# A change to a kernel

A Trainium2 kernel in Tile. Each change is traced through the code before it is run; then its result is given, and at the end why.

## The inputs

The reference program's inputs, by name, type and shape:

~~~text
L0_attn_hidden_states: float32 [1, 1024, 512]
L0_attn_wq: float32 [512, 6144]
L0_attn_wkv: float32 [512, 8256]
L0_attn_wo: float32 [4096, 512]
L0_ffn_W_gate: float32 [512, 8]
L0_ffn_b_gate: float32 [8]
L0_ffn_W_e: float32 [8, 512, 512]
L0_ffn_b_e: float32 [8, 512]
L1_attn_in_proj_w: float32 [10304, 512]
L1_attn_conv_weight: float32 [6144, 4]
L1_attn_conv_bias: float32 [6144]
L1_attn_dt_bias: float32 [64]
L1_attn_A_log: float32 [64]
L1_attn_D: float32 [64]
L1_attn_norm_weight: float32 [4096]
L1_attn_out_proj_w: float32 [512, 4096]
L1_ffn_W_up: float32 [512, 512]
L1_ffn_gate_w: float32 [4, 512]
L1_ffn_expert_bias: float32 [4]
L1_ffn_lora_A: float32 [4, 8, 512]
L1_ffn_lora_B: float32 [4, 512, 8]
~~~

## The kernel

This version passes the check below.

~~~python
from contextlib import ExitStack
import concourse.bass as bass
import concourse.tile as tile
from concourse import mybir
from concourse.masks import (
    make_causal_mask,
    make_identity,
    make_lower_triangular,
    make_upper_triangular,
)
from concourse._compat import with_exitstack
F32 = mybir.dt.float32
AF = mybir.ActivationFunctionType
ALU = mybir.AluOpType
AX = mybir.AxisListType
PSUM = bass.MemoryType.PSUM
P = 128
S = 1024
D = 512
NT = S // P
KT = D // P
EPS = 1e-5
AH = 32
ADN = 128
ADQ = 192
HG = 4
NE = 8
NE1 = 4
RANK = 8
MH = 64
MP = 64
MN = 128
MG = 8
MI = MH * MP
HPG = MH // MG
NCH = S // P
@with_exitstack
def macaron_kernel(
    ctx: ExitStack,
    tc: tile.TileContext,
    x_in: bass.AP,
    wq: bass.AP,
    wkv: bass.AP,
    wo: bass.AP,
    w_gate: bass.AP,
    b_gate: bass.AP,
    w_e: bass.AP,
    b_e: bass.AP,
    in_wt: bass.AP,
    conv_p: bass.AP,
    dt_bias: bass.AP,
    a_log: bass.AP,
    d_skip: bass.AP,
    norm_w: bass.AP,
    out_wt: bass.AP,
    up_wt: bass.AP,
    lora_gate_t: bass.AP,
    exp_bias: bass.AP,
    lora_b: bass.AP,
    out: bass.AP,
):
    nc = tc.nc
    const = ctx.enter_context(tc.tile_pool(name="const", bufs=1))
    wpool = ctx.enter_context(tc.tile_pool(name="wpool", bufs=4))
    lnp = ctx.enter_context(tc.tile_pool(name="lnp", bufs=2))
    pbig = ctx.enter_context(tc.tile_pool(name="pbig", bufs=2, space=PSUM))
    psml = ctx.enter_context(tc.tile_pool(name="psml", bufs=4, space=PSUM))
    x = const.tile([P, NT, D], F32, tag="x", name="x")
    hT = const.tile([P, KT, S], F32, tag="hT", name="hT")
    x_src = x_in.rearrange("(t p) d -> p t d", p=P)
    for t in range(NT):
        nc.sync.dma_start(x[:, t, :], x_src[:, t, :])
    ident = const.tile([P, P], F32, tag="ident", name="ident")
    make_identity(nc, ident)
    neg_half = const.tile([P, 1], F32, tag="neg_half", name="neg_half")
    nc.gpsimd.memset(neg_half, -0.5)
    upper = const.tile([P, P], F32, tag="upper", name="upper")
    make_upper_triangular(nc, upper, val=1.0, diag=True)
    after = const.tile([P, P], F32, tag="after", name="after")
    make_lower_triangular(nc, after, val=1.0, diag=False)
    ones = const.tile([P, P], F32, tag="ones", name="ones")
    nc.gpsimd.memset(ones, 1.0)
    causal = const.tile([P, P], F32, tag="causal", name="causal")
    make_causal_mask(nc, causal, mask_val=-1e30)
    rank8 = const.tile([P, NE], F32, tag="rank8", name="rank8")
    for e in range(NE):
        nc.gpsimd.memset(rank8[:, e : e + 1], float(NE - e))
    gate_w = const.tile([P, KT, NE], F32, tag="gate_w", name="gate_w")
    nc.scalar.dma_start(gate_w, w_gate.rearrange("(k p) e -> p k e", p=P))
    gate_b = const.tile([P, NE], F32, tag="gate_b", name="gate_b")
    nc.scalar.dma_start(gate_b, b_gate.partition_broadcast(P))
    lg_w = const.tile([P, KT, NE1 * RANK + NE1], F32, tag="lg_w", name="lg_w")
    nc.scalar.dma_start(lg_w, lora_gate_t.rearrange("(k p) c -> p k c", p=P))
    lb_w = const.tile([NE1 * RANK, D], F32, tag="lb_w", name="lb_w")
    nc.scalar.dma_start(lb_w, lora_b)
    ebias = const.tile([P, NE1], F32, tag="ebias", name="ebias")
    nc.scalar.dma_start(ebias, exp_bias.partition_broadcast(P))
    def weights(src, name):
        w = wpool.tile([P, KT, D], F32, tag="w", name=name)
        nc.sync.dma_start(w, src.rearrange("(k p) c -> p k c", p=P))
        return w
    def rsqrt(dst, src, scale, eps, n):
        nc.vector.tensor_scalar(dst, src, scale, eps, ALU.mult, ALU.add)
        nc.gpsimd.tensor_tensor(dst, dst, neg_half.to_broadcast([P, n]), ALU.pow)
    def transposes(src, n):
        ps = psml.tile([P, 512], F32, tag="ps", name="ps_tr")
        for i in range(n):
            nc.tensor.transpose(ps[:, i * P : (i + 1) * P], src(i), ident)
        return ps
    def layernorm():
        for t in range(NT):
            st = lnp.tile([P, 6], F32, tag="st", name="ln_st")
            nc.vector.bn_stats(st, x[:, t, :])
            mv = lnp.tile([P, 2], F32, tag="mv", name="ln_mv")
            nc.vector.bn_aggr(mv, st)
            rs = lnp.tile([P, 1], F32, tag="rs", name="ln_rs")
            rsqrt(rs, mv[:, 1:2], 1.0, EPS, 1)
            xn = lnp.tile([P, D], F32, tag="xn", name="ln_xn")
            nc.vector.tensor_scalar(xn, x[:, t, :], mv[:, 0:1], rs, ALU.subtract, ALU.mult)
            ps = transposes(lambda i: xn[:, i * P : (i + 1) * P], KT)
            nc.scalar.copy(
                hT[:, :, t * P : (t + 1) * P], ps.rearrange("p (k c) -> p k c", k=KT)
            )
    def first_of_max(pool, lg, n, tag):
        rk = rank8[:, NE - n : NE].unsqueeze(1).to_broadcast([P, NT, n])
        m = pool.tile([P, NT], F32, tag=f"{tag}m", name=f"{tag}_m")
        nc.vector.tensor_reduce(m, lg, AX.X, ALU.max)
        eq = pool.tile([P, NT, n], F32, tag=f"{tag}eq", name=f"{tag}_eq")
        nc.vector.tensor_tensor(
            eq, lg, m.unsqueeze(2).to_broadcast([P, NT, n]), ALU.is_equal
        )
        nc.vector.tensor_tensor(eq, eq, rk, ALU.mult)
        first = pool.tile([P, NT], F32, tag=f"{tag}f", name=f"{tag}_f")
        nc.vector.tensor_reduce(first, eq, AX.X, ALU.max)
        sel = pool.tile([P, NT, n], F32, tag=f"{tag}sel", name=f"{tag}_sel")
        nc.vector.tensor_tensor(
            sel, rk, first.unsqueeze(2).to_broadcast([P, NT, n]), ALU.is_equal
        )
        return sel
    def project(ps, cols, w, c0, n, t0):
        for k in range(KT):
            nc.tensor.matmul(
                ps[:, cols : cols + n],
                lhsT=w[:, k, c0 : c0 + P],
                rhs=hT[:, k, t0 : t0 + n],
                start=(k == 0),
                stop=(k == KT - 1),
            )
    def tokens_times(ps, t, w, n, last=True):
        for k in range(KT):
            nc.tensor.matmul(
                ps[:, :n],
                lhsT=hT[:, k, t * P : (t + 1) * P],
                rhs=w[:, k, :n],
                start=(k == 0),
                stop=(last and k == KT - 1),
            )
    def expert_ffn(tag):
        layernorm()
        with tc.tile_pool(name=f"{tag}r", bufs=1) as rp, tc.tile_pool(
            name=f"{tag}w", bufs=3
        ) as wk:
            lg = rp.tile([P, NT, NE], F32, tag="lg", name="lg")
            for t in range(NT):
                ps = psml.tile([P, 512], F32, tag="ps", name="ps_gate")
                tokens_times(ps, t, gate_w, NE)
                nc.vector.tensor_tensor(lg[:, t, :], ps[:, :NE], gate_b, ALU.add)
            sel1 = first_of_max(rp, lg, NE, "a")
            rest = rp.tile([P, NT, NE], F32, tag="rest", name="rest")
            nc.vector.scalar_tensor_tensor(rest, sel1, -3e38, lg, ALU.mult, ALU.add)
            sel2 = first_of_max(rp, rest, NE, "b")
            coef = rp.tile([P, NT, NE], F32, tag="coef", name="coef")
            nc.vector.tensor_tensor(coef, sel1, sel2, ALU.add)
            nc.vector.tensor_scalar(coef, coef, 0.25, None, ALU.mult)
            for e in range(NE):
                w = weights(w_e[e], "w_e")
                be = wk.tile([P, D], F32, tag="be", name="be")
                nc.sync.dma_start(be, b_e[e].partition_broadcast(P))
                for t in range(NT):
                    ps = psml.tile([P, 512], F32, tag="ps", name="ps_e")
                    tokens_times(ps, t, w, D)
                    y = wk.tile([P, D], F32, tag="y", name="y_e")
                    nc.vector.tensor_tensor(y, ps, be, ALU.add)
                    nc.scalar.activation(y, y, AF.Relu, scale=coef[:, t, e : e + 1])
                    nc.gpsimd.tensor_tensor(x[:, t, :], x[:, t, :], y, ALU.add)
    def lora_ffn(tag, store):
        layernorm()
        nz = NE1 * RANK
        with tc.tile_pool(name=f"{tag}r", bufs=1) as rp, tc.tile_pool(
            name=f"{tag}w", bufs=3
        ) as wk:
            w = weights(up_wt, "w_up")
            zl = rp.tile([P, NT, nz + NE1], F32, tag="zl", name="zl")
            for t in range(NT):
                ps = psml.tile([P, 512], F32, tag="ps", name="ps_z")
                tokens_times(ps, t, lg_w, nz + NE1)
                nc.scalar.copy(zl[:, t, :], ps[:, : nz + NE1])
            lg = rp.tile([P, NT, NE1], F32, tag="lg", name="lg1")
            nc.vector.tensor_tensor(
                lg, zl[:, :, nz:], ebias.unsqueeze(1).to_broadcast([P, NT, NE1]), ALU.add
            )
            sel = first_of_max(rp, lg, NE1, "a")
            zm = rp.tile([P, NT, NE1, RANK], F32, tag="zm", name="zm")
            nc.vector.tensor_tensor(
                zm,
                zl[:, :, :nz].rearrange("p t (e r) -> p t e r", r=RANK),
                sel.unsqueeze(3).to_broadcast([P, NT, NE1, RANK]),
                ALU.mult,
            )
            def finish(t, ps):
                pz = psml.tile([P, 512], F32, tag="ps", name="ps_zt")
                nc.tensor.transpose(
                    pz[:nz, :P], zm[:, t, :, :].rearrange("p e r -> p (e r)"), ident
                )
                zt = wk.tile([nz, P], F32, tag="zt", name="zt")
                nc.vector.tensor_copy(zt, pz[:nz, :P])
                nc.tensor.matmul(ps, lhsT=zt, rhs=lb_w, start=False, stop=True)
                nc.vector.scalar_tensor_tensor(
                    x[:, t, :], ps, 0.5, x[:, t, :], ALU.mult, ALU.add
                )
                if store:
                    nc.sync.dma_start(out[t * P : (t + 1) * P, :], x[:, t, :])
            pending = []
            for t in range(NT):
                ps = psml.tile([P, 512], F32, tag="ps", name="ps_up")
                tokens_times(ps, t, w, D, last=False)
                pending.append((t, ps))
                if len(pending) > 2:
                    finish(*pending.pop(0))
            for item in pending:
                finish(*item)
    def attention():
        layernorm()
        scale = float(ADQ) ** -0.5
        wq_h = wq.rearrange("(k p) (h c) -> p k h c", p=P, c=ADQ)
        with tc.tile_pool(name="a_v", bufs=2) as vp, tc.tile_pool(
            name="a_qk", bufs=2
        ) as qkp, tc.tile_pool(name="a_p", bufs=3) as pp, tc.tile_pool(
            name="a_pt", bufs=2
        ) as ptp, tc.tile_pool(name="a_o", bufs=5) as op, tc.tile_pool(
            name="a_s", bufs=6
        ) as sp:
            state = {"pending": []}
            def scores(qT, kT, qt):
                n = (qt + 1) * P
                ps = pbig.tile([P, S], F32, tag="pb", name="ps_s")
                for j in range(0, n, 512):
                    m = min(512, n - j)
                    nc.tensor.matmul(
                        ps[:, j : j + m],
                        lhsT=qT[:, qt * P : (qt + 1) * P],
                        rhs=kT[:, j : j + m],
                        start=True,
                        stop=True,
                    )
                nc.vector.tensor_tensor(
                    ps[:, n - P : n], ps[:, n - P : n], causal, ALU.add
                )
                nm = sp.tile([P, 1], F32, tag="nm", name="nm")
                nc.vector.tensor_reduce(nm, ps[:, :n], AX.X, ALU.max, negate=True)
                pr = pp.tile([P, S], F32, tag="pr", name="pr")
                sm = sp.tile([P, 1], F32, tag="sm", name="sm")
                nc.scalar.activation(pr[:, :n], ps[:, :n], AF.Exp, bias=nm, accum_out=sm)
                nc.vector.reciprocal(sm, sm)
                nc.vector.tensor_scalar(pr[:, :n], pr[:, :n], sm, None, ALU.mult)
                return pr
            def values(v, hh, pT, oT, qg):
                ps = psml.tile([P, 512], F32, tag="ps", name="ps_o")
                last = 4 * qg + 3
                for kb in range(last + 1):
                    lo = max(0, kb * P - qg * 512)
                    nc.tensor.matmul(
                        ps[:, lo:512],
                        lhsT=v[:, kb, hh * P : (hh + 1) * P],
                        rhs=pT[:, kb, lo:512],
                        start=(kb == 0),
                        stop=(kb == last),
                    )
                nc.vector.tensor_copy(oT[:, qg * 512 : (qg + 1) * 512], ps)
            def attend(pr, qt, v, hh, pT, oT, after_head):
                c = (qt % 4) * P
                for j in range(0, qt + 1, 4):
                    nb = min(4, qt + 1 - j)
                    ps = transposes(
                        lambda i: pr[:, (j + i) * P : (j + i + 1) * P], nb
                    )
                    dst = pT[:, j : j + nb, c : c + P]
                    src = ps[:, : nb * P].rearrange("p (b c) -> p b c", c=P)
                    if (qt + j // 4) % 2 == 0:
                        nc.vector.tensor_copy(dst, src)
                    else:
                        nc.scalar.copy(dst, src)
                if qt % 4 == 3:
                    values(v, hh, pT, oT, qt // 4)
                if after_head is not None:
                    after_head()
            def flush(depth):
                while len(state["pending"]) > depth:
                    attend(*state["pending"].pop(0))
            def project_out(w, heads):
                for t in range(NT):
                    ps = psml.tile([P, 512], F32, tag="ps", name="ps_wo")
                    for hh in range(HG):
                        nc.tensor.matmul(
                            ps,
                            lhsT=heads[hh][:, t * P : (t + 1) * P],
                            rhs=w[:, hh, :],
                            start=(hh == 0),
                            stop=(hh == HG - 1),
                        )
                    nc.vector.tensor_tensor(x[:, t, :], x[:, t, :], ps, ALU.add)
            for g in range(AH // HG):
                c0 = g * HG * ADN
                wv = weights(wkv[:, AH * ADN + c0 : AH * ADN + c0 + 512], "w_v")
                wqg = wpool.tile([P, KT, D], F32, tag="w", name="w_q")
                for k in range(KT):
                    nc.sync.dma_start(
                        wqg[:, k, :].rearrange("p (h c) -> p h c", c=ADN),
                        wq_h[:, k, g * HG : (g + 1) * HG, :ADN],
                    )
                wkg = weights(wkv[:, c0 : c0 + 512], "w_k")
                wog = weights(wo[c0 : c0 + 512, :], "w_o")
                v = vp.tile([P, NT, 512], F32, tag="v", name="v")
                for t in range(NT):
                    ps = psml.tile([P, 512], F32, tag="ps", name="ps_v")
                    tokens_times(ps, t, wv, 512)
                    nc.scalar.copy(v[:, t, :], ps)
                heads = []
                for hh in range(HG):
                    qT = qkp.tile([P, S], F32, tag="qT", name="qT")
                    kT = qkp.tile([P, S], F32, tag="kT", name="kT")
                    for w, dst, mul in ((wqg, qT, scale), (wkg, kT, None)):
                        ps = pbig.tile([P, S], F32, tag="pb", name="ps_qk")
                        for half in range(2):
                            project(ps, half * 512, w, hh * P, 512, half * 512)
                        if mul is None:
                            nc.vector.tensor_copy(dst, ps)
                        else:
                            nc.scalar.activation(dst, ps, AF.Copy, scale=mul)
                    oT = op.tile([P, S], F32, tag="oT", name="oT")
                    heads.append(oT)
                    pT = None
                    for qt in range(NT):
                        if qt % 4 == 0:
                            pT = ptp.tile([P, NT, 512], F32, tag="pT", name="pT")
                        pr = scores(qT, kT, qt)
                        done = None
                        if hh == HG - 1 and qt == NT - 1:
                            done = lambda w=wog, hs=heads: project_out(w, hs)
                        state["pending"].append((pr, qt, v, hh, pT, oT, done))
                        flush(1)
            flush(0)
    def mamba():
        layernorm()
        with ExitStack() as ms:
            mc = ms.enter_context(tc.tile_pool(name="m_c", bufs=1))
            conv = mc.tile([P, (MI + 2 * MG * MN) // P, 5], F32, tag="conv", name="conv")
            nc.scalar.dma_start(conv, conv_p)
            dsk = mc.tile([P, MH], F32, tag="dsk", name="dsk")
            nc.scalar.dma_start(dsk, d_skip.partition_broadcast(P))
            dtp = mc.tile([P, NCH, MH], F32, tag="dtp", name="dtp")
            ecum = mc.tile([P, NCH, MH], F32, tag="ecum", name="ecum")
            erev = mc.tile([P, NCH, MH], F32, tag="erev", name="erev")
            etot = mc.tile([P, NCH, MH], F32, tag="etot", name="etot")
            dta = mc.tile([P, NCH, MH], F32, tag="dta", name="dta")
            with tc.tile_pool(name="m_dt", bufs=1) as dp:
                w_dt = dp.tile([P, KT, MH], F32, tag="w_dt", name="w_dt")
                nc.scalar.dma_start(
                    w_dt,
                    in_wt[:, 2 * MI + 2 * MG * MN :].rearrange("(k p) h -> p k h", p=P),
                )
                dtb = dp.tile([P, MH], F32, tag="dtb", name="dtb")
                nc.scalar.dma_start(dtb, dt_bias.partition_broadcast(P))
                av = dp.tile([P, MH], F32, tag="av", name="av")
                nc.scalar.dma_start(av, a_log.partition_broadcast(P))
                nc.scalar.activation(av, av, AF.Exp)
                nc.vector.tensor_scalar(av, av, -1.0, None, ALU.mult)
                full = [P, NCH, MH]
                z = dp.tile(full, F32, tag="z", name="dt_z")
                for c in range(NCH):
                    ps = psml.tile([P, 512], F32, tag="ps", name="ps_dt")
                    tokens_times(ps, c, w_dt, MH)
                    nc.vector.tensor_tensor(z[:, c, :], ps[:, :MH], dtb, ALU.add)
                ez = dp.tile(full, F32, tag="ez", name="dt_e")
                nc.vector.scalar_tensor_tensor(ez, z, -1.0, z, ALU.mult, ALU.min)
                nc.scalar.activation(ez, ez, AF.Exp)
                u = dp.tile(full, F32, tag="u", name="dt_u")
                nc.vector.tensor_scalar(u, ez, 1.0, None, ALU.add)
                lnu = dp.tile(full, F32, tag="lnu", name="dt_ln")
                nc.scalar.activation(lnu, u, AF.Ln)
                nc.vector.tensor_scalar(u, u, -1.0, None, ALU.add)
                flat = dp.tile(full, F32, tag="flat", name="dt_flat")
                nc.vector.tensor_scalar(flat, u, 0.0, None, ALU.is_equal)
                nc.vector.tensor_tensor(lnu, lnu, flat, ALU.add)
                nc.vector.tensor_tensor(u, u, flat, ALU.add)
                nc.vector.reciprocal(u, u)
                nc.vector.tensor_tensor(lnu, lnu, u, ALU.mult)
                nc.vector.tensor_tensor(lnu, lnu, ez, ALU.mult)
                nc.vector.scalar_tensor_tensor(dtp, z, 0.0, lnu, ALU.max, ALU.add)
                nc.vector.tensor_tensor(
                    dta, dtp, av.unsqueeze(1).to_broadcast(full), ALU.mult
                )
                nc.vector.tensor_scalar(dta, dta, -1e30, None, ALU.max)
                for lhs, dst in ((upper, ecum), (after, erev), (ones, etot)):
                    ps = psml.tile([P, 512], F32, tag="ps", name="ps_cum")
                    nc.tensor.matmul(
                        ps,
                        lhsT=lhs,
                        rhs=dta.rearrange("p c h -> p (c h)"),
                        start=True,
                        stop=True,
                    )
                    nc.scalar.activation(
                        dst.rearrange("p c h -> p (c h)"), ps, AF.Exp
                    )
            bcp = ms.enter_context(tc.tile_pool(name="m_bc", bufs=2))
            bp = ms.enter_context(tc.tile_pool(name="m_b", bufs=1))
            xtp = ms.enter_context(tc.tile_pool(name="m_xt", bufs=10))
            sgp = ms.enter_context(tc.tile_pool(name="m_sg", bufs=9))
            w2 = ms.enter_context(tc.tile_pool(name="m_w2", bufs=2))
            ep = ms.enter_context(tc.tile_pool(name="m_e", bufs=4))
            heads = [P, HPG, MP]
            def conv_silu(ps, ct, dst):
                nc.scalar.activation(
                    dst, ps, AF.Identity, bias=conv[:, ct, 4:5], scale=conv[:, ct, 3:4]
                )
                for s in (1, 2, 3):
                    nc.vector.scalar_tensor_tensor(
                        dst[:, s:],
                        ps[:, : S - s],
                        conv[:, ct, 3 - s : 4 - s],
                        dst[:, s:],
                        ALU.mult,
                        ALU.add,
                    )
                nc.scalar.activation(dst, dst, AF.Silu)
            def to_tokens(src, put):
                for c0 in (0, 4):
                    ps = transposes(
                        lambda i: src[:, (c0 + i) * P : (c0 + i + 1) * P], 4
                    )
                    put(c0, ps)
            for g in range(MG):
                w_x = weights(in_wt[:, MI + g * 512 : MI + (g + 1) * 512], "w_x")
                w_bc = wpool.tile([P, KT, D], F32, tag="w", name="w_bc")
                for i in range(2):
                    b0 = 2 * MI + i * MG * MN + g * MN
                    nc.sync.dma_start(
                        w_bc[:, :, i * P : (i + 1) * P],
                        in_wt[:, b0 : b0 + P].rearrange("(k p) c -> p k c", p=P),
                    )
                w_g = weights(in_wt[:, g * 512 : (g + 1) * 512], "w_g")
                w_o = weights(out_wt[g * 512 : (g + 1) * 512, :], "w_out")
                nw = w2.tile([P, D], F32, tag="nw", name="nw")
                nc.sync.dma_start(nw, norm_w[g * 512 : (g + 1) * 512].partition_broadcast(P))
                bT = bp.tile([P, S], F32, tag="bT", name="bT")
                cT = bcp.tile([P, S], F32, tag="cT", name="cT")
                btok = bcp.tile([P, NCH, P], F32, tag="btok", name="btok")
                xtok = [xtp.tile([P, D], F32, tag="xtok", name="xtok") for _ in range(NCH)]
                def put_b(c0, ps):
                    nc.vector.tensor_copy(
                        btok[:, c0 : c0 + 4, :].rearrange("p c n -> p (c n)"), ps
                    )
                def put_x(i):
                    def put(c0, ps):
                        for j in range(4):
                            dst = xtok[c0 + j][:, i * P : (i + 1) * P]
                            if j % 2:
                                nc.vector.tensor_copy(dst, ps[:, j * P : (j + 1) * P])
                            else:
                                nc.scalar.copy(dst, ps[:, j * P : (j + 1) * P])
                    return put
                later = None
                for i in range(6):
                    ps = pbig.tile([P, S], F32, tag="pb", name="ps_conv")
                    w, col = (w_bc, i * P) if i < 2 else (w_x, (i - 2) * P)
                    for half in range(2):
                        project(ps, half * 512, w, col, 512, half * 512)
                    if i == 0:
                        dst, ct, put = bT, MI // P + g, put_b
                    elif i == 1:
                        dst, ct, put = cT, MI // P + MG + g, None
                    else:
                        dst = w2.tile([P, S], F32, tag="xc", name="xc")
                        ct, put = 4 * g + i - 2, put_x(i - 2)
                    conv_silu(ps, ct, dst)
                    if later is not None:
                        to_tokens(*later)
                    later = (dst, put) if put is not None else None
                sg = []
                for c in range(NCH):
                    ps = psml.tile([P, 512], F32, tag="ps", name="ps_g")
                    tokens_times(ps, c, w_g, 512)
                    sgc = sgp.tile([P, D], F32, tag="sg", name="sg")
                    nc.scalar.activation(sgc, ps, AF.Silu)
                    nc.gpsimd.tensor_tensor(sgc, sgc, nw, ALU.mult)
                    sg.append(sgc)
                    if c == 0 and later is not None:
                        to_tokens(*later)
                gt = bcp.tile([P, NCH, P], F32, tag="gt", name="gt")
                for c0 in (0, 4):
                    ps = psml.tile([P, 512], F32, tag="ps", name="ps_bc")
                    for i in range(4):
                        tok = slice((c0 + i) * P, (c0 + i + 1) * P)
                        nc.tensor.matmul(
                            ps[:, i * P : (i + 1) * P],
                            lhsT=bT[:, tok],
                            rhs=cT[:, tok],
                            start=True,
                            stop=True,
                        )
                    nc.vector.tensor_tensor(
                        gt[:, c0 : c0 + 4, :],
                        ps.rearrange("p (c l) -> p c l", l=P),
                        upper.unsqueeze(1).to_broadcast([P, 4, P]),
                        ALU.mult,
                    )
                h0 = g * HPG
                prev = {"state": None}
                def per_head(a, c, h0=h0):
                    return a[:, c, h0 : h0 + HPG].unsqueeze(2).to_broadcast(heads)
                def as_heads(a):
                    return a.rearrange("p (h d) -> p h d", d=MP)
                def decays(c, gt=gt, xtok=xtok, h0=h0, per_head=per_head):
                    es = []
                    for q in range(2):
                        m = w2.tile([P, 4, P], F32, tag="m", name="m_seg")
                        ha = h0 + 4 * q
                        nc.gpsimd.tensor_tensor(
                            m,
                            upper.unsqueeze(1).to_broadcast([P, 4, P]),
                            dta[:, c, ha : ha + 4].unsqueeze(2).to_broadcast([P, 4, P]),
                            ALU.mult,
                        )
                        ps = psml.tile([P, 512], F32, tag="ps", name="ps_seg")
                        nc.tensor.matmul(
                            ps,
                            lhsT=after,
                            rhs=m.rearrange("p h l -> p (h l)"),
                            start=True,
                            stop=True,
                        )
                        e = ep.tile([P, 4, P], F32, tag="e", name="e_seg")
                        nc.scalar.activation(e.rearrange("p h l -> p (h l)"), ps, AF.Exp)
                        nc.vector.tensor_tensor(
                            e, e, gt[:, c, :].unsqueeze(1).to_broadcast([P, 4, P]), ALU.mult
                        )
                        es.append(e)
                    xdt = w2.tile([P, D], F32, tag="xdt", name="xdt")
                    nc.gpsimd.tensor_tensor(
                        as_heads(xdt), as_heads(xtok[c]), per_head(dtp, c), ALU.mult
                    )
                    xw = None
                    if c < NCH - 1:
                        xw = w2.tile([P, D], F32, tag="xw", name="xw")
                        nc.gpsimd.tensor_tensor(
                            as_heads(xw), as_heads(xdt), per_head(erev, c), ALU.mult
                        )
                    xd = w2.tile([P, D], F32, tag="xd", name="xd")
                    nc.gpsimd.tensor_tensor(
                        as_heads(xd),
                        as_heads(xtok[c]),
                        dsk[:, h0 : h0 + HPG].unsqueeze(2).to_broadcast(heads),
                        ALU.mult,
                    )
                    return es, xdt, xw, xd
                def scan(c, es, xdt, xw, xd, cT=cT, btok=btok, sg=sg, prev=prev, per_head=per_head):
                    before = prev["state"]
                    pd = psml.tile([P, 512], F32, tag="ps", name="ps_diag")
                    for h in range(HPG):
                        nc.tensor.matmul(
                            pd[:, h * MP : (h + 1) * MP],
                            lhsT=es[h // 4][:, h % 4, :],
                            rhs=xdt[:, h * MP : (h + 1) * MP],
                            start=True,
                            stop=True,
                        )
                    y = w2.tile([P, D], F32, tag="y", name="y_m")
                    nc.vector.tensor_tensor(y, pd, xd, ALU.add)
                    if before is not None:
                        po = psml.tile([P, 512], F32, tag="ps", name="ps_off")
                        nc.tensor.matmul(
                            po,
                            lhsT=cT[:, c * P : (c + 1) * P],
                            rhs=before,
                            start=True,
                            stop=True,
                        )
                        yo = w2.tile([P, D], F32, tag="yo", name="yo")
                        nc.vector.tensor_tensor(
                            as_heads(yo), as_heads(po), per_head(ecum, c), ALU.mult
                        )
                        nc.vector.tensor_tensor(y, y, yo, ALU.add)
                    if c < NCH - 1:
                        pst = psml.tile([P, 512], F32, tag="ps", name="ps_st")
                        nc.tensor.matmul(pst, lhsT=btok[:, c, :], rhs=xw, start=True, stop=True)
                        st = w2.tile([P, D], F32, tag="state", name="state")
                        if before is None:
                            nc.vector.tensor_copy(st, pst)
                        else:
                            nc.gpsimd.tensor_tensor(
                                as_heads(st), as_heads(before), per_head(etot, c), ALU.mult
                            )
                            nc.vector.tensor_tensor(st, st, pst, ALU.add)
                        prev["state"] = st
                    yn = w2.tile([P, D], F32, tag="yn", name="yn")
                    ss = w2.tile([P, 1], F32, tag="ss", name="ss")
                    nc.scalar.activation(yn, y, AF.Square, accum_out=ss)
                    rsqrt(ss, ss, 1.0 / D, EPS, 1)
                    nc.vector.scalar_tensor_tensor(yn, y, ss, sg[c], ALU.mult, ALU.mult)
                    return c, yn
                def project_out(c, yn, w_o=w_o):
                    ps = transposes(lambda i: yn[:, i * P : (i + 1) * P], 4)
                    yt = w2.tile([P, 4, P], F32, tag="yt", name="yt")
                    nc.scalar.copy(yt.rearrange("p k c -> p (k c)"), ps)
                    po = psml.tile([P, 512], F32, tag="ps", name="ps_out")
                    for k in range(4):
                        nc.tensor.matmul(
                            po, lhsT=yt[:, k, :], rhs=w_o[:, k, :], start=(k == 0), stop=(k == 3)
                        )
                    nc.vector.tensor_tensor(x[:, c, :], x[:, c, :], po, ALU.add)
                ready = decays(0)
                done = None
                for c in range(NCH):
                    nxt = decays(c + 1) if c + 1 < NCH else None
                    now = scan(c, *ready)
                    if done is not None:
                        project_out(*done)
                    ready, done = nxt, now
                project_out(*done)
    expert_ffn("f0")
    attention()
    expert_ffn("f1")
    lora_ffn("f2", False)
    mamba()
    lora_ffn("f3", True)
def kernel(**inputs):
    import numpy as np
    import concourse.bacc as bacc
    from concourse.bass_utils import run_bass_kernel_spmd
    a = {k: np.asarray(v) for k, v in inputs.items()}
    n_conv = (MI + 2 * MG * MN) // P
    conv_p = np.concatenate(
        [a["L1_attn_conv_weight"], a["L1_attn_conv_bias"][:, None]], axis=1
    )
    laid = {
        "x": a["L0_attn_hidden_states"].reshape(S, D),
        "wq": a["L0_attn_wq"],
        "wkv": a["L0_attn_wkv"],
        "wo": a["L0_attn_wo"],
        "w_gate": a["L0_ffn_W_gate"],
        "b_gate": a["L0_ffn_b_gate"],
        "w_e": a["L0_ffn_W_e"],
        "b_e": a["L0_ffn_b_e"],
        "in_wt": a["L1_attn_in_proj_w"].T,
        "conv_p": conv_p.reshape(n_conv, P, 5).transpose(1, 0, 2),
        "dt_bias": a["L1_attn_dt_bias"],
        "a_log": a["L1_attn_A_log"],
        "d_skip": a["L1_attn_D"],
        "norm_w": a["L1_attn_norm_weight"],
        "out_wt": a["L1_attn_out_proj_w"].T,
        "up_wt": a["L1_ffn_W_up"].T,
        "lora_gate_t": np.concatenate(
            [a["L1_ffn_lora_A"].reshape(NE1 * RANK, D), a["L1_ffn_gate_w"]], axis=0
        ).T,
        "exp_bias": a["L1_ffn_expert_bias"],
        "lora_b": a["L1_ffn_lora_B"].transpose(0, 2, 1).reshape(NE1 * RANK, D),
    }
    nc = bacc.Bacc("TRN2", target_bir_lowering=False, num_devices=1)
    arrays, args = {}, []
    for name, value in laid.items():
        value = np.ascontiguousarray(value)
        arrays[f"in_{name}_dram"] = value
        args.append(
            nc.dram_tensor(
                f"in_{name}_dram", value.shape, mybir.dt.from_np(value.dtype), kind="ExternalInput"
            ).ap()
        )
    args.append(nc.dram_tensor("out_0_dram", (S, D), F32, kind="ExternalOutput").ap())
    with tile.TileContext(nc) as tc:
        macaron_kernel(tc, *args)
    r = run_bass_kernel_spmd(nc, [arrays], core_ids=[0])
    return r.results[0]["out_0_dram"].reshape(1, S, D)
~~~

## The check

Each version is built for the chip and then run in the instruction-level simulator with its race detector on. The run must end, and the outputs must be finite and agree with the reference within bounds. A version can fail by a data race, a semaphore race, a deadlock, NaN or inf, wrong values, a read of memory that it has not written, or a refusal by the build. The simulator fills memory that was never written with NaN and refuses most reads of bytes that still belong to an earlier tile. Tile gives a tile its slot at its first write; tiles of one tag take their slots in the order in which the code first writes them, while other ready work may be reordered; a deadlock over slots is found when the kernel is built. The race detector takes semaphore waits and drains, with what follows from them, as order. Queue order serves between TensorE's matmuls and transposes, except in the row-tile case below; on another engine it does not order a compute instruction's write after an earlier compute instruction's read, whatever the distance. It also counts as data races, when nothing orders them, two engines on one PSUM bank and 32-partition quadrant, reads included; two matmuls from different row tiles of one tiling mode into one bank and quadrant; and two Pool instructions in which different Q7 cores both read or both write the same 16 partitions, the cores being counted from each operand's start partition. A wait on an engine's compute instruction covers its earlier compute instructions. Most reads of SBUF or PSUM bytes last written under another tensor's name are refused, padding included.

## Change 1, to the kernel above

~~~diff
--- before.py
+++ after.py
@@ -10,6 +10,8 @@
 )
 from concourse._compat import with_exitstack
 F32 = mybir.dt.float32
+I32 = mybir.dt.int32
+U32 = mybir.dt.uint32
 AF = mybir.ActivationFunctionType
 ALU = mybir.AluOpType
 AX = mybir.AxisListType
@@ -25,6 +27,7 @@
 ADQ = 192
 HG = 4
 NE = 8
+NS = 2 * S // P + NE - 1
 NE1 = 4
 RANK = 8
 MH = 64
@@ -65,6 +68,9 @@
     lnp = ctx.enter_context(tc.tile_pool(name="lnp", bufs=2))
     pbig = ctx.enter_context(tc.tile_pool(name="pbig", bufs=2, space=PSUM))
     psml = ctx.enter_context(tc.tile_pool(name="psml", bufs=4, space=PSUM))
+    dram = ctx.enter_context(tc.tile_pool(name="dram", bufs=1, space=bass.MemoryType.DRAM))
+    rows = dram.tile([NS * P, D], F32, tag="rows", name="rows")
+    outs = dram.tile([NS * P, D], F32, tag="outs", name="outs")
     x = const.tile([P, NT, D], F32, tag="x", name="x")
     hT = const.tile([P, KT, S], F32, tag="hT", name="hT")
     x_src = x_in.rearrange("(t p) d -> p t d", p=P)
@@ -78,6 +84,14 @@
     make_upper_triangular(nc, upper, val=1.0, diag=True)
     after = const.tile([P, P], F32, tag="after", name="after")
     make_lower_triangular(nc, after, val=1.0, diag=False)
+    before = const.tile([P, P], F32, tag="before", name="before")
+    make_upper_triangular(nc, before, val=1.0, diag=False)
+    order_i = const.tile([P, NS], I32, tag="order_i", name="order_i")
+    nc.gpsimd.iota(order_i, pattern=[[1, NS]], base=0, channel_multiplier=0)
+    order = const.tile([P, NS], F32, tag="order", name="order")
+    nc.vector.tensor_copy(order, order_i)
+    steps = const.tile([P, NT], F32, tag="steps", name="steps")
+    nc.vector.tensor_scalar(steps, order[:, :NT], float(P), None, ALU.mult)
     ones = const.tile([P, P], F32, tag="ones", name="ones")
     nc.gpsimd.memset(ones, 1.0)
     causal = const.tile([P, P], F32, tag="causal", name="causal")
@@ -107,7 +121,7 @@
         for i in range(n):
             nc.tensor.transpose(ps[:, i * P : (i + 1) * P], src(i), ident)
         return ps
-    def layernorm():
+    def layernorm(keep=None):
         for t in range(NT):
             st = lnp.tile([P, 6], F32, tag="st", name="ln_st")
             nc.vector.bn_stats(st, x[:, t, :])
@@ -115,7 +129,10 @@
             nc.vector.bn_aggr(mv, st)
             rs = lnp.tile([P, 1], F32, tag="rs", name="ln_rs")
             rsqrt(rs, mv[:, 1:2], 1.0, EPS, 1)
-            xn = lnp.tile([P, D], F32, tag="xn", name="ln_xn")
+            if keep is None:
+                xn = lnp.tile([P, D], F32, tag="xn", name="ln_xn")
+            else:
+                xn = keep[:, t, :]
             nc.vector.tensor_scalar(xn, x[:, t, :], mv[:, 0:1], rs, ALU.subtract, ALU.mult)
             ps = transposes(lambda i: xn[:, i * P : (i + 1) * P], KT)
             nc.scalar.copy(
@@ -156,10 +173,18 @@
                 stop=(last and k == KT - 1),
             )
     def expert_ffn(tag):
-        layernorm()
-        with tc.tile_pool(name=f"{tag}r", bufs=1) as rp, tc.tile_pool(
-            name=f"{tag}w", bufs=3
-        ) as wk:
+        with tc.tile_pool(name=f"{tag}wa", bufs=1) as wap, tc.tile_pool(
+            name=f"{tag}r", bufs=1
+        ) as rp, tc.tile_pool(name=f"{tag}w", bufs=3) as wk:
+            w_all = wap.tile([P, NE, KT, D], F32, tag="w_all", name="w_all")
+            b_all = wap.tile([P, NE, D], F32, tag="b_all", name="b_all")
+            for e in range(NE):
+                nc.sync.dma_start(
+                    w_all[:, e, :, :], w_e[e].rearrange("(k p) c -> p k c", p=P)
+                )
+                nc.sync.dma_start(b_all[:, e, :], b_e[e].partition_broadcast(P))
+            xn_all = rp.tile([P, NT, D], F32, tag="xn", name="xn_all")
+            layernorm(xn_all)
             lg = rp.tile([P, NT, NE], F32, tag="lg", name="lg")
             for t in range(NT):
                 ps = psml.tile([P, 512], F32, tag="ps", name="ps_gate")
@@ -169,20 +194,128 @@
             rest = rp.tile([P, NT, NE], F32, tag="rest", name="rest")
             nc.vector.scalar_tensor_tensor(rest, sel1, -3e38, lg, ALU.mult, ALU.add)
             sel2 = first_of_max(rp, rest, NE, "b")
-            coef = rp.tile([P, NT, NE], F32, tag="coef", name="coef")
-            nc.vector.tensor_tensor(coef, sel1, sel2, ALU.add)
-            nc.vector.tensor_scalar(coef, coef, 0.25, None, ALU.mult)
-            for e in range(NE):
-                w = weights(w_e[e], "w_e")
-                be = wk.tile([P, D], F32, tag="be", name="be")
-                nc.sync.dma_start(be, b_e[e].partition_broadcast(P))
-                for t in range(NT):
-                    ps = psml.tile([P, 512], F32, tag="ps", name="ps_e")
-                    tokens_times(ps, t, w, D)
-                    y = wk.tile([P, D], F32, tag="y", name="y_e")
-                    nc.vector.tensor_tensor(y, ps, be, ALU.add)
-                    nc.scalar.activation(y, y, AF.Relu, scale=coef[:, t, e : e + 1])
-                    nc.gpsimd.tensor_tensor(x[:, t, :], x[:, t, :], y, ALU.add)
+            sums = rp.tile([P, NT + 1, NE], F32, tag="sums", name="sums")
+            nc.gpsimd.memset(sums[:, 0, :], 0.0)
+            both = rp.tile([P, NT, NE], F32, tag="both", name="both")
+            nc.vector.tensor_tensor(both, sel1, sel2, ALU.add)
+            for t in range(NT):
+                nc.vector.tensor_tensor(
+                    sums[:, t + 1, :], sums[:, t, :], both[:, t, :], ALU.add
+                )
+            ps = psml.tile([P, 512], F32, tag="ps", name="ps_rank")
+            ne = NT * NE
+            nc.tensor.matmul(
+                ps[:, ne : ne + NE], lhsT=ones, rhs=sums[:, NT, :], start=True, stop=True
+            )
+            nc.tensor.matmul(
+                ps[:, :ne],
+                lhsT=ones,
+                rhs=sums[:, :NT, :].rearrange("p t e -> p (t e)"),
+                start=True,
+                stop=False,
+            )
+            nc.tensor.matmul(
+                ps[:, :ne],
+                lhsT=before,
+                rhs=both.rearrange("p t e -> p (t e)"),
+                start=False,
+                stop=True,
+            )
+            more = rp.tile([P, NE, NT], F32, tag="more", name="more")
+            nc.vector.tensor_tensor(
+                more,
+                ps[:, ne : ne + NE].unsqueeze(2).to_broadcast([P, NE, NT]),
+                steps[:, :NT].unsqueeze(1).to_broadcast([P, NE, NT]),
+                ALU.is_gt,
+            )
+            nt = rp.tile([P, NE], F32, tag="nt", name="n_tiles")
+            nc.vector.tensor_reduce(nt, more, AX.X, ALU.add)
+            nc.vector.tensor_scalar(nt, nt, 1.0, None, ALU.max)
+            ends = rp.tile([P, NE], F32, tag="ends", name="ends")
+            nc.vector.tensor_tensor_scan(
+                ends, ones[:, :NE], nt, 0.0, ALU.mult, ALU.add
+            )
+            base = rp.tile([P, NE], F32, tag="base", name="base")
+            nc.vector.tensor_tensor(base, ends, nt, ALU.subtract)
+            at = rp.tile([P, NT, NE], F32, tag="at", name="at")
+            nc.vector.scalar_tensor_tensor(
+                at,
+                base.unsqueeze(1).to_broadcast([P, NT, NE]),
+                float(P),
+                ps[:, :ne].rearrange("p (t e) -> p t e", e=NE),
+                ALU.mult,
+                ALU.add,
+            )
+            slot = []
+            for i, sel in enumerate((sel1, sel2)):
+                mine = rp.tile([P, NT, NE], F32, tag=f"mine{i}", name="mine")
+                nc.vector.tensor_tensor(mine, at, sel, ALU.mult)
+                mf = rp.tile([P, NT], F32, tag=f"mf{i}", name="slot_f")
+                nc.vector.tensor_reduce(mf, mine, AX.X, ALU.add)
+                mi = rp.tile([P, NT], U32, tag=f"mi{i}", name="slot_i")
+                nc.vector.tensor_copy(mi, mf)
+                slot.append(mi)
+            for t in range(NT):
+                for i in range(2):
+                    nc.gpsimd.indirect_dma_start(
+                        out=rows,
+                        out_offset=bass.IndirectOffsetOnAxis(ap=slot[i][:, t : t + 1], axis=0),
+                        in_=xn_all[:, t, :],
+                        in_offset=None,
+                        bounds_check=NS * P - 1,
+                        oob_is_err=True,
+                    )
+            past = rp.tile([P, NS, NE], F32, tag="past", name="past")
+            nc.vector.tensor_tensor(
+                past,
+                ends.unsqueeze(1).to_broadcast([P, NS, NE]),
+                order.unsqueeze(2).to_broadcast([P, NS, NE]),
+                ALU.is_le,
+            )
+            of = rp.tile([P, NS], F32, tag="of", name="of_f")
+            nc.vector.tensor_reduce(of, past, AX.X, ALU.add)
+            nc.vector.tensor_scalar(of, of, float(NE - 1), None, ALU.min)
+            of_i = rp.tile([P, NS], I32, tag="of_i", name="of_i")
+            nc.vector.tensor_copy(of_i, of)
+            for s in range(NS):
+                xs = wk.tile([P, D], F32, tag="xs", name="xs")
+                nc.sync.dma_start(xs, rows[s * P : (s + 1) * P, :])
+                ps = transposes(lambda i: xs[:, i * P : (i + 1) * P], KT)
+                xt = wk.tile([P, KT, P], F32, tag="xt", name="xt_s")
+                nc.scalar.copy(xt.rearrange("p k c -> p (k c)"), ps)
+                low, high = max(0, s - (NS - NE)), min(s, NE - 1)
+                ep = nc.tensor.value_load(of_i[0:1, s : s + 1], min_val=low, max_val=high)
+                ev = nc.vector.value_load(of_i[0:1, s : s + 1], min_val=low, max_val=high)
+                ps = psml.tile([P, 512], F32, tag="ps", name="ps_e")
+                for k in range(KT):
+                    nc.tensor.matmul(
+                        ps,
+                        lhsT=xt[:, k, :],
+                        rhs=w_all[:, bass.ds(ep, 1), k, :].rearrange("p e c -> p (e c)"),
+                        start=(k == 0),
+                        stop=(k == KT - 1),
+                    )
+                y = wk.tile([P, D], F32, tag="y", name="y_e")
+                nc.vector.tensor_tensor(
+                    y,
+                    ps,
+                    b_all[:, bass.ds(ev, 1), :].rearrange("p e c -> p (e c)"),
+                    ALU.add,
+                )
+                nc.scalar.activation(y, y, AF.Relu, scale=0.25)
+                nc.scalar.dma_start(outs[s * P : (s + 1) * P, :], y)
+            for t in range(NT):
+                for i in range(2):
+                    g = wk.tile([P, D], F32, tag=f"g{i}", name="g_e")
+                    nc.gpsimd.indirect_dma_start(
+                        out=g,
+                        out_offset=None,
+                        in_=outs,
+                        in_offset=bass.IndirectOffsetOnAxis(ap=slot[i][:, t : t + 1], axis=0),
+                        bounds_check=NS * P - 1,
+                        oob_is_err=True,
+                    )
+                    nc.vector.tensor_tensor(x[:, t, :], x[:, t, :], g, ALU.add)
     def lora_ffn(tag, store):
         layernorm()
         nz = NE1 * RANK
~~~

### Trace

1. The hunks in order.
 - Names I32 and U32, and NS = 2*1024/128 + 8 - 1 = 23.
 - DRAM pool `dram` with `rows` and `outs`, each [2944, 512] F32.
 - Const tiles `before`, `order_i`, `order`, `steps`.
 - `layernorm(keep)` may write its rows into a slice of the caller's tile.
 - `expert_ffn` opens pools wa, r, w and loads all eight weight matrices and biases.
 - Counting and slots: `sums`, `both`, bank `ps_rank`, `more`, `nt`, `ends`, `base`, `at`, `mine`, `mf`, `mi`.
 - Scatter of `xn_all` into `rows`; expert index per tile (`past`, `of`, `of_i`).
 - A 23-trip loop loads `rows`, multiplies, and stores `outs`; 16 gathers then add into x.

2. SBUF space in expert_ffn, with 32-byte rounding.
 - Const: x and hT 32768, six [P,P] tiles 3072, gate_w, lg_w and lb_w 2752, seven small tiles 352, giving 38944.
 - wpool is 32768 and lnp is 2*(2048+96) = 4288, giving 76000.
 - The wa pool is 65536+16384 = 81920, giving 157920.
 - The r pool is 16384 for xn plus 4384 for the rest, giving 178688.
 - The w pool has five tags of 2048 with 3 buffers, 30720, giving 209408.
 - About 212,800 bytes are usable, so about 3,400 bytes remain.

3. SBUF space in mamba, which shares the grown const pool.
 - Start 76000; m_c is 960+256+10240 = 11456, giving 87456.
 - m_bc 24576, m_b 4096, m_xt 20480 and m_sg 18432 give 155040.
 - m_w2 is 2*(10*2048+4096+32) = 49216, giving 204256; m_e 8192 gives 212448.
 - That leaves about 400 bytes. A coarser rounding would exceed the limit, but 32 bytes on each of 128 partitions fits. This is a residual risk, not a finding.

4. Does the name `before` clash in mamba? `scan` assigns its own local `before = prev["state"]`, and expert_ffn reads the outer one. There is no clash.

5. Is `ps_rank` accumulated correctly?
 - The first matmul writes columns 64..71 with start and stop.
 - The second has start=True on columns 0..63. It clears the bits of the whole bank, but not data, as the Trainium skill's PSUM page says. The totals at 64..71 stay and nothing is added to them later.
 - The third has start=False on columns 0..63, whose bits the second has just set, so it adds.
 - All three have K=M=128 and no row tiles. `more` and `at` each take one PSUM input and follow the matmuls by tracked dependencies.

6. Are the ranks right? For t=0, `sums[:,0,:]` is zero, so the rank is `before` times `both`: the chosen tokens in earlier partitions. For t=4, `ones` times sums[4] adds all tokens of tiles 0..3. For t=7 it adds tiles 0..6. `sums[:, NT, :]` gives the expert totals. The ranks are unique within an expert.

7. Tile counts.
 - `more` compares the count with 0,128,...,896, so its sum is ceil(n/128). An expert has at most 1024 tokens, hence at most 8 tiles, and eight steps suffice.
 - An empty expert gets 1 tile. The total is at most 23, since 16 + 8*127/128 is below 24 and an empty expert adds only 1/128 more, with at most six empty.
 - The scan computes ends = 1*prev + nt, and `base` = ends - nt. Slots are therefore below 2944, and the bounds checks hold.

8. Register ranges. `low` is max(0, s-15) and `high` is min(s,7).
 - s=0 gives 0..0; s=11 gives 0..7; s=22 gives 7..7.
 - Experts 0..e fill at most 16+e tiles, so slot s belongs to an expert of at least s-15. Each expert has at least one tile, so the index is at most s. Surplus tiles give 8, cut to 7 by `ALU.min`. The ranges hold.

9. Operands of the loop. The dynamic slice of `w_all` is a moving operand [128,512] in SBUF. The bias add takes one PSUM and one SBUF input. The indirect DMAs are issued from Pool, where they belong, with [P,1] U32 offsets converted from exact small floats. The printed code does not show how the builder treats a bare tile as `out=rows`; nothing rests on that here.

10. Who writes each byte of `rows` before the first load?
 - The only writers are the scatters, `out=rows` with `in_=xn_all[:, t, :]`: 8 t times 2 i times 128 partitions, which is 2048 rows by step 6.
 - The readers are `nc.sync.dma_start(xs, rows[s * P : (s + 1) * P, :])` for s=0..22: 2944 rows.
 - No memset or DMA fills the other 896. With counts such as 250 for expert 0, nt is 2, and rows 250..255 belong to no token.
 - Could a lucky routing avoid it? No: 2048 unique targets cannot cover 2944 rows, and the load loop skips no tile.

11. What follows the read?
 - Trip s=0 reads rows 0..127, complete only if expert 0 has at least 128 tokens. In a middle trip the last tile of an expert is partial unless its count is a multiple of 128. By trip s=22, unwritten rows have certainly been read.
 - The unwritten rows are NaN-filled. `transposes` passes them through TensorE against `ident`; if that were evaluated as a product, NaN times 0 would spread to the other tokens too. Otherwise NaN stays in padding columns of `xt` and padding rows of `y`, which are stored to `outs`.
 - The gathers read only the 2048 used slots, so harmless padding on the data path is possible, but it does not remove the read itself. The check fails a read of memory that was not written.

12. Does the second call, f1, matter? The same `rows` tile persists and routing may differ, but the first call has already read unwritten rows.

13. Ordering of scatter, load, store and gather. `rows` and `outs` are pool tiles, so their accesses are tracked and the semaphores are generated. The scatters name distinct rows within one DMA, as the Trainium skill's DMA page requires, and later DMAs wait on completion. The coefficient moved into `scale=0.25` gives the same sum as before, because relu is applied per expert.

14. Layernorm with `keep`: `xn_all[:, t, :]` is written by VectorE before its transposes and before the scatter. Nothing is read early there.

15. Weighing. The certain fault on every schedule is the load of 896 rows of `rows` that nothing wrote, met in f0's tile loop. It should be reported as a read of unwritten memory, or as NaN met on the way if the detector names the value. The mamba margin of about 400 bytes is only a possible build refusal. The forecast is a failure by reading never-written memory.

Verdict before the run: it reads memory that it has not written, or goes out of bounds (chance of passing: 8 in 100).

### Result

The version produced NaN or inf.

~~~text
NonfiniteError: rows_72 has 4096 nan elements, 6.25%
~~~

## Trying a fix

Step 10 found it. The 4096 NaN elements are 8 rows of 512, and 6.25% makes the checked read 65536 elements, one [128, 512] load of `rows` into `xs`. A repair must write every row of `rows` before the scatters; one zero fill before f0 covers any routing.

~~~diff
--- before.py
+++ after.py
@@ -95,4 +95,8 @@
     ones = const.tile([P, P], F32, tag="ones", name="ones")
     nc.gpsimd.memset(ones, 1.0)
+    blank = lnp.tile([P, D], F32, tag="xn", name="blank")
+    nc.gpsimd.memset(blank, 0.0)
+    for s in range(NS):
+        nc.sync.dma_start(rows[s * P : (s + 1) * P, :], blank)
     causal = const.tile([P, P], F32, tag="causal", name="causal")
     make_causal_mask(nc, causal, mask_val=-1e30)
~~~

The 23 fills write all 2944 rows, and the scatters wait for them through the tracked tile `rows`. Padding then holds zeros in f0 and zeros or old finite rows in f1, and no gather takes it. `blank` uses the existing `xn` slots of `lnp`, so mamba keeps its margin of about 400 bytes. The main risk is a fault later in the run, such as a race around the indirect DMAs or the register-indexed operands, which the first error hid. Chance of passing: 84 in 100.

The patched version passed the check.

The pass confirms that the missing rows of `rows` were the only fault this check met, and with the patched version not run on a chip it shows no more. It is a cure: the fills give the padding zeros in f0, f1 finds there zeros or finite rows that f0 scattered, and packing, scatter and gather stay. It adds 23 stores, which the scatters must await. The try's "must write every row of `rows` before the scatters" is stricter than the rule: only the 896 rows that no scatter writes lack a value, and any ordered write of them before the loads would do. `outs` needs no such fill, since the loop stores all 23 blocks before the gathers.

## Why change 1 failed

The deciding rule is the check's: memory that was never written is filled with NaN, so a load needs a writer for every row it covers, used later or not. Before the change `tokens_times` read `hT`, which `layernorm` writes whole, and nothing was staged in a padded DRAM tile.

On a chip (not run) the padding would hold leftover bytes. The final gathers take only used slots. Harm depends on whether `transposes`, a TensorE matmul against `ident`, lets a NaN or Inf row reach other tokens' columns.

The trace in hindsight. The forecast was right about the cause: step 10 decided it, and its count holds. The closing label, "reading never-written memory", was one of two reports that step 15 allowed; the result was the other, NaN. Also recounted and holding: the totals 209408 and 212448 of steps 2 and 3, the 23-tile bound of step 7 and the register ranges of step 8. The runs settle step 3's doubt about space, because the program was built, and step 9's about the bare `out=rows`, because the patched version keeps those scatters and its outputs agree with the reference. Step 11's question of NaN times 0 stays open, since the message concerns `rows` itself and the patched version leaves only finite values there.

To carry over. When a change packs data into buckets padded to whole tiles through a scatter, count the rows written against the rows that the later fixed-size loads read; padding that a load covers needs a defined source even if its results are never gathered.
